# A change to a kernel

A Trainium2 kernel in raw Bass. Each change is traced through the code before it is run; then its result is given, and at the end why.

## The inputs

The reference program's inputs, by name, type and shape:

~~~text
x: float32 [32, 256, 128]
adj: float32 [32, 256, 256]
L0_gnn_w_se: float32 [3, 128]
L0_gnn_b_se: float32 [3]
L0_gnn_conv1_w: float32 [128, 128, 1]
L0_gnn_bn1_g: float32 [128]
L0_gnn_bn1_b: float32 [128]
L0_gnn_bn1_m: float32 [128]
L0_gnn_bn1_v: float32 [128]
L0_gnn_conv2_w: float32 [128, 128, 17]
L0_gnn_bn2_g: float32 [128]
L0_gnn_bn2_b: float32 [128]
L0_gnn_bn2_m: float32 [128]
L0_gnn_bn2_v: float32 [128]
L0_gnn_w_msg: float32 [128, 128]
L0_gnn_b_msg: float32 [128]
L0_gnn_w_ih: float32 [384, 256]
L0_gnn_b_ih: float32 [384]
L0_gnn_w_hh: float32 [384, 128]
L0_gnn_b_hh: float32 [384]
L1_gnn_eps: float32 [1]
L1_gnn_W1: float32 [128, 256]
L1_gnn_b1: float32 [256]
L1_gnn_W2: float32 [256, 128]
L1_gnn_b2: float32 [128]
~~~

## The kernel

This version passes the check below. Parts that the changes do not touch are left out, as marked.

~~~python
import concourse.bass as bass
from concourse import mybir
from contextlib import ExitStack
F32 = mybir.dt.float32
F32R = mybir.dt.float32r
ALU = mybir.AluOpType
ACT = mybir.ActivationFunctionType
BN_EPS = 1e-5
LN_EPS = 1e-5
def build_program(nc, x, adj, w_se, b_se, conv1_w, bn1_g, bn1_b, bn1_m, bn1_v, conv2_w, bn2_g, bn2_b, bn2_m,
                  bn2_v, w_msg, b_msg, w_ih, b_ih, w_hh, b_hh, eps, W1, b1, W2, b2, out):
    B, N, D = x.shape
    HID = W1.shape[1]
    TAPS = conv2_w.shape[2]
    P = 128
    BP = 2
    PAIRS = B // BP
    QUADS = PAIRS // 2
    M = N // 2
    T = BP * N
    TILES = T // P
    PAD = TAPS // 2
    J = N // 4
    JP = J + 5
    HP = 4 * JP
    VN = 4 * JP
    HLEN = 4 * HP + 8
    GLEN = 4 * HP + 4
    HALF = 4 * J
    AHEAD = 3
    RING, NAT_RING, T_RING = 4, 3, 5
    assert D == P and M == P and HID == 2 * P and TAPS == 17 and PAIRS % 2 == 0 and PAIRS >= 6
    ALPHAS = (1.0, 2.0, 0.5)
    LAMBDAS = tuple(1.0 / (2 * a * (a * a - b) * (a * a - c))
                    for a, b, c in ((1.0, 4.0, 0.25), (2.0, 1.0, 0.25), (0.5, 1.0, 4.0)))
    INF = 6
    def plus(a):
        return 2 * a
    def minus(a):
        return 2 * a + 1
# ... lines 41 to 48 left out
    SW = P + 4
# ... lines 50 to 54 left out
    with ExitStack() as ctx:
        def sb(name, shape, dt=F32):
            return ctx.enter_context(nc.sbuf_tensor(name, shape, dt))
        def sem(name):
            return ctx.enter_context(nc.semaphore(name))
        ps = ctx.enter_context(nc.psum_tensor("ps", [P, 8, 512], F32))
        CV, A1, DA, DB, GR, GNH, GNI, GZ = range(8)
        ident = sb("ident", [P, P])
# ... lines 63 to 68 left out
        msg_nat = sb("msg_nat", [P, D])
        se_nat = sb("se_nat", [3, D])
# ... lines 71 to 76 left out
        msgse = sb("msgse", [P, SW])
# ... lines 78 to 82 left out
        bn_scale = sb("bn_scale", [P, 2])
# ... lines 84 to 89 stand in the diff
        eps_col = sb("eps_col", [P, 1])
# ... lines 91 to 95 left out
        minus_half = sb("minus_half", [P, 2 * TILES])
# ... lines 97 to 101 left out
        x_hi = [sb(f"x_hi{k}", [P, T], F32R) for k in range(RING)]
        x_lo = [sb(f"x_lo{k}", [P, T], F32R) for k in range(RING)]
        hs = sb("hs", [P, HLEN])
        g1 = sb("g1", [P, GLEN])
# ... lines 106 to 110 left out
        m_pm = sb("m_pm", [P, 4, 2, J])
# ... lines 112 to 121 left out
        adjT = [sb(f"adjT{k}", [P, BP, 512]) for k in range(2)]
        hidden = sb("hidden", [P, 2, T])
        u_nat = [tile[:, k, :].rearrange("o (i g) -> o i g", g=4) for tile in (hidden, expd, amask) for k in range(2)]
        pool_even, pool_odd, tap_even, tap_odd = (tile[:, k, :].rearrange("o (i g) -> o i g", g=4)
                                                  for tile in adjT for k in range(2))
# ... lines 127 to 138 left out
        mean = sb("mean", [P, 2 * TILES])
# ... lines 140 to 144 left out
        neg_mean = sb("neg_mean", [P, 2 * TILES])
        x1 = sb("x1", [P, TILES, D])
# ... lines 147 to 153 left out
        conv2_loaded = sem("conv2_loaded")
# ... lines 155 to 162 left out
        msgse_turned = sem("msgse_turned")
        conv1_hi_ready = sem("conv1_hi_ready")
        conv1_split = sem("conv1_split")
        cols_ready = sem("cols_ready")
        msgse_ready = sem("msgse_ready")
# ... lines 168 to 172 left out
        ls_ready = sem("ls_ready")
# ... lines 174 to 179 left out
        u_ready = sem("u_ready")
        w_turned = sem("w_turned")
        w_hi_ready = sem("w_hi_ready")
        w_split = sem("w_split")
# ... lines 184 to 203 left out
        agg_done = sem("agg_done")
# ... lines 205 to 207 left out
        xT_ready = sem("xT_ready")
        x_hi_ready = sem("x_hi_ready")
        h1_ready = sem("h1_ready")
        xs_ready = sem("xs_ready")
        msg_ready = sem("msg_ready")
        rows_ready = sem("rows_ready")
# ... lines 214 to 216 left out
        minus_copied = sem("minus_copied")
        xc_hi_ready = sem("xc_hi_ready")
        xn_hi_ready = sem("xn_hi_ready")
        ghn_ready = sem("ghn_ready")
# ... lines 221 to 227 left out
        x_ready = sem("x_ready")
# ... lines 229 to 232 left out
        v_step = sem("v_step")
        v_ready = sem("v_ready")
        v_split = sem("v_split")
        pm_ready = sem("pm_ready")
        y_added = sem("y_added")
# ... lines 238 to 247 left out
        ln_terms = sem("ln_terms")
# ... lines 249 to 259 left out
        WHOLE, HALVES = (0, BP), ((0, 1), (1, 1))
# ... lines 261 to 264 left out
        def columns_of(piece):
            return slice(N * piece[0], N * (piece[0] + piece[1]))
        def bank_of(piece, whole, halves):
            return whole if piece == WHOLE else halves[piece[0]]
# ... lines 269 to 275 left out
        def head(i):
            return i + AHEAD if i + AHEAD < PAIRS else None
# ... lines 278 to 280 left out
            return BOTH_SLOTS if i >= 2 else LN1_SLOTS
# ... lines 282 to 288 stand in the diff
            return 1 + max(n for n, (_, first, _) in enumerate(WAVES) if first <= block_)
        def turn_bank(k):
# ... lines 291 to 297 stand in the diff
        @block.sync
# ... lines 299 to 342 left out
        def _(pool):
            pool.memset(ident[:], 0.0).then_inc(ident_zero, 1)
# ... lines 345 to 347 left out
            pool.memset(msgse[:, P + 3:SW], 0.0)
            pool.memset(hs[:], 0.0).then_inc(pads_ready, 1)
# ... lines 350 to 355 stand in the diff
            pool.memset(lr[:].bitcast(F32), 0.0).then_inc(consts_ready, 1)
# ... lines 357 to 361 left out
            pool.wait_ge(conv2_loaded, 16)
            pool.tensor_tensor(pool_even, taps[:, :, :, 0], taps[:, :, :, 2], ALU.add).then_inc(pool_taps, 1)
            pool.tensor_tensor(pool_odd, taps[:, :, :, 1], taps[:, :, :, 3], ALU.add).then_inc(pool_taps, 1)
            pool.wait_ge(pool_taps, 2)
            pool.tensor_tensor(u_nat[minus(0)], pool_even, pool_odd, ALU.subtract).then_inc(unit_ready, 1)
            pool.wait_ge(bn_var, 1)
# ... lines 368 to 378 stand in the diff
                    pool.wait_ge(lr_turned, k)
                pool.wait_ge(s_ready, k + 1)
                pool.tensor_tensor(s_sq[:], s_nat[:], s_nat[:], ALU.mult)
# ... lines 382 to 395 left out
                for at in (3, 9):
                    ins = pool.tensor_scalar(lr[:, :, S_PAD + at:S_PAD + at + 3], lo.bitcast(F32), -2.0, 0.0,
# ... lines 398 to 405 stand in the diff
                    .then_inc(ln_shift, 1)
# ... lines 407 to 438 left out
        def _(act):
            act.dma_start(conv2_nat, conv2_w).then_inc(conv2_loaded, 16)
# ... lines 441 to 444 left out
                act.dma_start(vecs[at:at + n, :], vector.rearrange("(k c) -> k c", k=n)).then_inc(vecs_loaded, 16)
# ... lines 446 to 453 stand in the diff
                if k >= 2 and k % 2 == 0:
                    act.wait_ge(v_ready, 4 * (k // 2 - 1) + 1)
                src = ps[:, conv1_bank(k), :].rearrange("c (b p m) -> c b p m", b=BP, p=2)
                for b in range(BP):
                    dst = hs[:, (at + b) * HP + PAD:(at + b) * HP + PAD + N].rearrange("c (m p) -> c p m", p=2)
                    ins = act.activation(dst, src[:, b], ACT.Relu, bias=bn_shift[:, 0:1], scale=bn_scale[:, 0:1])
                ins.then_inc(h1_ready, 1)
            def shift_x(k):
                act.wait_ge(xT_ready, k + 1)
# ... lines 463 to 466 left out
            def relu_msg(k):
                act.wait_ge(msg_added, k + 1)
                if k >= 2:
                    act.wait_ge(xn_done, k - 1)
                act.activation(msg[k % 2][:], msg_pre[:], ACT.Relu).then_inc(msg_ready, 1)
            def copy_rows(i):
                act.wait_ge(lr_turned, i + 1)
                if i >= 1:
                    act.wait_ge(dist_done, i)
                act.activation(left[:], ps[0:S_ROWS, GNH, :], ACT.Copy)
                act.activation(right[:], ps[S_PAD:S_PAD + S_ROWS, GNH, :], ACT.Copy).then_inc(rows_ready, 1)
            def exponential(i):
                act.wait_ge(dist_done, i + 1)
                if i >= 1:
                    act.wait_ge(amask_ready, i)
                act.activation(expd[:], ps[:, DA:DB + 1, :], ACT.Exp, scale=-1.0).then_inc(exp_ready, 1)
            def adj_off_diagonal(i):
                act.wait_ge(adj_diag_ready, i + 1)
                if i >= 2:
                    act.wait_ge(agg_done, i - 1)
                act.activation(adjT[i % 2][:, :, P:3 * P], ps[:, DA:DB + 1, P:3 * P], ACT.Copy)\
                    .then_inc(adj_off_ready, 1)
            def v_first(q, g):
                vs = slice(2 * g, min(2 * g + 2, 7))
                act.wait_ge(v_ready, 4 * q + g + 1)
                if q >= 1:
                    if g < 3:
                        act.wait_ge(plus_done, 3 * (q - 1) + g + 1)
                    else:
                        act.wait_ge(inf_done, q)
                act.activation(v_hi[:, vs, :], v_t[:, vs, :], ACT.Copy).then_inc(v_hi_ready, 1)
            def copy_minus(q, a):
                act.wait_ge(minus_done, 3 * q + a + 1)
                if 3 * q + a >= 1:
                    act.wait_ge(pm_ready, 3 * q + a)
                act.activation(m_minus[:], ps[:, POINT_BANK[minus(a)], 0:HALF], ACT.Copy, scale=ALPHAS[a])\
                    .then_inc(minus_copied, 1)
            def conv_first(i):
                act.wait_ge(conv_added, i // 2 + 1)
                if i >= 1:
                    act.wait_ge(z_done, i)
                act.activation(xc_hi[:], yc[(i // 2) % 2][:, i % 2, :], ACT.Relu).then_inc(xc_hi_ready, 1)
            def xn_first(i):
                act.wait_ge(xn_done, i + 1)
                act.activation(xn_hi[:], ps[:, GNI, :], ACT.Copy).then_inc(xn_hi_ready, 1)
            def gate_hidden(i):
                act.wait_ge(xgate_done, i + 1)
                act.activation(ghn[:], ps[:, GNH, :], ACT.Identity, bias=cols[:, BHH + GATE_N:BHH + GATE_N + 1])\
                    .then_inc(ghn_ready, 1)
            def gates(i):
# ... lines 517 to 521 left out
                for piece in (WHOLE,) if i + 1 < PAIRS else HALVES:
                    cs = columns_of(piece)
                    act.activation(n_t[:, cs], u[:, cs], ACT.Tanh, bias=cols[:, BIH + GATE_N:BIH + GATE_N + 1])\
                        .then_inc(n_ready, 1)
            def ln1_apply(n, ln, piece=WHOLE):
                bank = bank_of(piece, GR, (GR, GNH))
                act.wait_ge(ln_shift, ln)
                for t in tile_range(piece):
                    ins = act.activation(x1[:, t, :], ps[:, bank, t * P:(t + 1) * P], ACT.Identity,
# ... lines 531 to 537 stand in the diff
                cs = columns_of(piece)
                act.wait_ge(hidden0_done if piece == WHOLE else hidden1_done, n)
                act.activation(hidden[:, 0, cs], hidden_psum(piece, 0), ACT.Relu, bias=cols[:, B1:B1 + 1])
                act.wait_ge(hidden1_done, n)
                act.activation(hidden[:, 1, cs], hidden_psum(piece, 1), ACT.Relu, bias=cols[:, B1 + 1:B1 + 2])\
                    .then_inc(hidden_ready, 1)
            def ln2_apply(i, ln):
                act.wait_ge(ln_shift, ln)
                if i >= 2:
                    act.wait_ge(out_free[i % 2], 16 * (i // 2))
                for t in range(TILES):
                    ins = act.activation(out_tile(i)[:, t, :], y2[:, t, :], ACT.Identity,
                                         bias=shift[:, TILES + t:TILES + t + 1],
                                         scale=rstd[:, TILES + t:TILES + t + 1])
                ins.then_inc(out_ready, 1)
            def copy_wave(n):
                bank, first, blocks = WAVES[n]
                act.wait_ge(w_turned, n + 1)
                act.activation(w_hi[:, first:first + blocks, :], ps[:, bank, 0:blocks * P], ACT.Copy)\
                    .then_inc(w_hi_ready, 1)
            act.wait_ge(conv1_turned, 1)
            act.activation(conv1_hi[:], ps[:, GZ, 0:P], ACT.Copy).then_inc(conv1_hi_ready, 1)
            copy_x(0)
# ... lines 561 to 648 stand in the diff
                agg_first(PAIRS + k, HALVES[k])
            for k in range(BP):
                gin_relu(PAIRS + k, HALVES[k])
# ... lines 652 to 658 left out
            ins.then_inc(out_ready, 1)
# ... lines 660 to 666 stand in the diff
                bank, first, blocks = WAVES[n]
# ... lines 668 to 684 stand in the diff
                return tile[:, at:at + 4 * VN].rearrange("c (j s) -> c j s", s=4)[:, :, 0:n]
            def v_pair(q, a, step):
                dve.wait_ge(v_step, step)
                if q >= 1:
                    dve.wait_ge(v_split, 4 * (q - 1) + a + 1)
                dve.scalar_tensor_tensor(v_t[:, plus(a), :], ev[:, :, 0], ALPHAS[a], ev[:, :, 1],
                                         ALU.mult, ALU.add)
                dve.scalar_tensor_tensor(v_t[:, minus(a), :], ev[:, :, 0], -ALPHAS[a], ev[:, :, 1],
# ... lines 693 to 706 stand in the diff
            def v_infinite(q):
# ... lines 708 to 710 left out
                dve.scalar_tensor_tensor(at, padded(g1, 2, 1), -4.25, padded(g1, 4, 1), ALU.mult, ALU.add)\
                    .then_inc(v_step, 1)
                dve.wait_ge(v_step, STEPS * q + 6)
                dve.tensor_tensor(at, at, padded(g1, 0, 1), ALU.add).then_inc(v_ready, 1)
            def v_second(q, g):
                vs = slice(2 * g, min(2 * g + 2, 7))
                dve.wait_ge(v_hi_ready, 4 * q + g + 1)
                dve.tensor_tensor(v_lo[:, vs, :], v_t[:, vs, :], v_hi[:, vs, :].bitcast(F32), ALU.subtract)\
# ... lines 719 to 734 stand in the diff
                    dve.wait_ge(ls_ready, 1)
                dve.wait_ge(pm_ready, n)
                if a > 0:
                    dve.wait_ge(y_added, n - 1)
                pm = m_pm[:].rearrange("c b s j -> c (b s) j")
                for p1 in range(2):
                    ins = dve.scalar_tensor_tensor(sums(q, p1), pm, ls[:, p1, a:a + 1], sums(q, p1),
                                                   ALU.mult, ALU.add)
                ins.then_inc(y_added, 1)
            def conv_out_infinite(q):
                dve.wait_ge(inf_done, q + 1)
                dve.wait_ge(y_added, 3 * q + 3)
# ... lines 747 to 754 left out
            def message_out(k):
# ... lines 756 to 779 left out
            def xn_second(i):
                dve.wait_ge(xn_hi_ready, i + 1)
                dve.tensor_tensor(xn_lo[:], ps[:, GNI, :], xn_hi[:].bitcast(F32), ALU.subtract)\
                    .then_inc(xn_ready, 1)
# ... lines 784 to 797 left out
            def ln1_tiles(n, piece=WHOLE):
                bank = bank_of(piece, GR, (GR, GNH))
# ... lines 800 to 808 left out
            def join_halves(n, slots, ins):
# ... lines 810 to 816 left out
                dve.scalar_tensor_tensor(var[:, slots], var[:, slots], 1.0 / D, ln_eps[:, slots],
                                         ALU.mult, ALU.add).then_inc(ln_terms, 1)
                dve.wait_ge(ln_terms, n)
# ... lines 820 to 826 stand in the diff
            def ln2_residual(n, piece=WHOLE):
                bank, ts = bank_of(piece, A1, (GNI, GZ)), tiles_of(piece)
                dve.wait_ge(gin_done, n)
# ... lines 830 to 866 stand in the diff
            dve.tensor_scalar(b_rs[:], b_rz[:, 0:1], 0.5, None, ALU.mult)
            dve.tensor_scalar(b_zs[:], b_rz[:, 1:2], -0.5, None, ALU.mult).then_inc(setup_done, 1)
            dve.wait_ge(ident_ready, 1)
            dve.tensor_scalar(diag[:], ident[:], eps1[:, 0:1], None, ALU.mult).then_inc(eps_ready, 1)
            for i in range(PAIRS):
                q, even = i // 2, i % 2 == 0
                ahead = q + 1 if not even and q + 1 < QUADS else None
                if i >= 1:
                    state_out(i - 1)
                if i == 0:
                    split_wave(5)
                    split_wave(6)
# ... lines 879 to 899 stand in the diff
                        split_wave(8)
# ... lines 901 to 911 stand in the diff
                        v_second(q + 1, 0)
# ... lines 913 to 922 stand in the diff
                        v_second(ahead, 2)
                        v_infinite(ahead)
                        v_second(ahead, 3)
# ... lines 926 to 932 stand in the diff
                dve.wait_ge(n_ready, PAIRS + k)
                dve.wait_ge(z_tanh, PAIRS)
                last_x = xT[(PAIRS - 1) % T_RING]
                dve.tensor_tensor(d[:, cs], last_x[:, cs], n_t[:, cs], ALU.subtract).then_inc(last_d_ready, 1)
                dve.wait_ge(last_d_ready, 1 + k)
                dve.scalar_tensor_tensor(d[:, cs], z_t[:, cs], 1.0, d[:, cs], ALU.add, ALU.mult)\
                    .then_inc(e_ready, 1)
# ... lines 940 to 948 stand in the diff
            join_halves(TAIL_LN2_WHOLE, LN2_SLOTS, ins)
# ... lines 950 to 961 left out
        def _(pe):
# ... lines 963 to 977 left out
            def point_minus(q, a):
                i = 2 * q + (0 if a == 2 else -1)
                if q == 0:
                    pe.wait_ge(w_split, max(wave_of(FIRST[minus(a)]), wave_of(W16)))
# ... lines 982 to 989 stand in the diff
            def point_plus(q, a):
                i = 2 * q + (-1 if a == 0 else 0)
                if q == 0:
                    pe.wait_ge(w_split, wave_of(FIRST[plus(a)]))
                if a == 0 and i < 0:
                    pe.wait_ge(h1_ready, 3)
                elif a == 0 and i >= 1:
# ... lines 997 to 1002 stand in the diff
            def point_infinite(q):
                if q == 0:
                    pe.wait_ge(w_split, wave_of(FIRST[INF]))
                pe.wait_ge(v_split, 4 * q + 4)
                pe.wait_ge(ghn_ready, 2 * q + 1)
                point(q, INF).then_inc(inf_done, 1)
            def turn_wave(n):
                bank, first, blocks = WAVES[n]
# ... lines 1011 to 1025 left out
            def turn_x(k):
# ... lines 1027 to 1037 left out
            def point_bank_free(i):
                if i == 0:
                    pe.wait_ge(pm_ready, 1)
                if i % 2 == 0:
                    pe.wait_ge(minus_copied, 3 * (i // 2) + 3)
# ... lines 1043 to 1045 left out
                    pe.wait_ge(w_ready, i)
            def first_conv(k):
# ... lines 1048 to 1055 stand in the diff
                pe.matmul(dst, conv1_lo[:], hi, start=False, stop=True).then_inc(conv1_done, 1)
# ... lines 1057 to 1063 stand in the diff
                    pe.wait_ge(msg_added, 2)
# ... lines 1065 to 1075 left out
            def turn_lr(i):
# ... lines 1077 to 1085 stand in the diff
                for t in range(TILES):
                    ins = pe.transpose(ps[:, GNH, t * P:(t + 1) * P], lr[:, t, :].bitcast(F32), ident[:])
                ins.then_inc(lr_turned, 1)
            def distances(i):
                pe.wait_ge(rows_ready, i + 1)
# ... lines 1091 to 1108 left out
            def x_gates(i):
                hi, lo = x_hi[i % RING], x_lo[i % RING]
                pe.wait_ge(rows_ready, i + 1)
                if i >= 1:
# ... lines 1113 to 1118 stand in the diff
                if i >= 1:
# ... lines 1120 to 1130 left out
            def batch_products(piece, bank, stationary, moving):
                for k in range(piece[0], piece[0] + piece[1]):
                    for t in range(2):
                        ins = pe.matmul(ps[:, bank, k * N:(k + 1) * N], stationary[:, 2 * k + t, :],
                                        moving[:, k, t * N:(t + 1) * N], start=(t == 0), stop=(t == 1))
                return ins
# ... lines 1137 to 1143 stand in the diff
                batch_products(WHOLE, GNI, msg[i % 2], amask).then_inc(xn_done, 1)
            def turn_y(n, piece=WHOLE):
                bank = bank_of(piece, GR, (GR, GNH))
# ... lines 1147 to 1150 left out
            def aggregate(n, i, piece=WHOLE):
# ... lines 1152 to 1154 left out
                if piece == WHOLE:
                    if head(i + 1) is not None:
                        pe.wait_ge(x_ready, head(i + 1) + 1)
                    elif i >= 1:
                        pe.wait_ge(y2_ready, i)
# ... lines 1160 to 1166 stand in the diff
                pe.wait_ge(h_ready, n)
# ... lines 1168 to 1178 left out
            def gin_out(n, piece=WHOLE):
                bank = bank_of(piece, A1, (GNI, GZ))
                pe.wait_ge(hidden_ready, n)
                pe.wait_ge(h_ready, n)
                for t in tile_range(piece):
                    for h in range(2):
                        ins = pe.matmul(ps[:, bank, t * P:(t + 1) * P], hidden[:, h, t * P:(t + 1) * P],
                                        gin2[:, h, :], start=(h == 0), stop=(h == 1))
                ins.then_inc(gin_done, 1)
            pe.wait_ge(ident_ready, 1)
            pe.wait_ge(conv1_loaded, 16)
            pe.transpose(ps[:, GZ, 0:P], conv1_nat[:], ident[:]).then_inc(conv1_turned, 1)
            turn_x(0)
            pe.wait_ge(vecs_loaded, 16 * 11)
            pe.transpose(ps[:, CV, 0:VECS], vecs[:], ident[0:VECS, 0:VECS]).then_inc(vecs_turned, 1)
            turn_x(1)
# ... lines 1195 to 1244 stand in the diff
                    point_plus(ahead, 0)
# ... lines 1246 to 1251 left out
                if i == 0:
                    pe.wait_ge(w_split, 6)
                    turn_wave(7)
# ... lines 1255 to 1283 stand in the diff
                gin_hidden(PAIRS + k, PAIRS - 1, HALVES[k])
            for k in range(BP):
                gin_out(PAIRS + k, HALVES[k])
# ... lines 1287 to 1306 left out
~~~

## The check

Each version is built for the chip and then run in the instruction-level simulator with its race detector on. The run must end, and the outputs must be finite and agree with the reference within bounds. A version can fail by a data race, a semaphore race, a deadlock, NaN or inf, wrong values, a read of memory that it has not written, or a refusal by the build. The simulator fills memory that was never written with NaN and refuses most reads of bytes that still belong to an earlier tile.

## Change 1, to the kernel above

~~~diff
--- before.py
+++ after.py
@@ -84,6 +84,7 @@
         bn_shift = sb("bn_shift", [P, 2])
         bn_t = sb("bn_t", [P, 2])
         ls = sb("ls", [P, 2, 3])
+        lambdas = sb("lambdas", [P, 2, 3])
         b_rz = sb("b_rz", [P, 2])
         b_rs = sb("b_rs", [P, 1])
         b_zs = sb("b_zs", [P, 1])
@@ -282,7 +283,7 @@
         TAIL_LN1 = [PAIRS + k for k in range(BP)]
         TAIL_LN2_WHOLE = PAIRS + BP
         TAIL_LN2 = [PAIRS + BP + 1 + k for k in range(BP)]
-        WAVES = [(DA, 0, 4), (DB, 4, 4), (CV, 8, 4), (GR, 12, 4), (GZ, 16, 4), (GR, 20, 4), (GZ, 24, 4),
+        WAVES = [(CV, 0, 4), (GZ, 4, 4), (GR, 8, 4), (GNH, 12, 4), (GZ, 16, 4), (GR, 20, 4), (GZ, 24, 4),
                  (GR, 28, 4), (A1, 32, 3), (GR, 35, 3)]
         assert sum(n for _, _, n in WAVES) == BLOCKS
         def wave_of(block_):
@@ -291,7 +292,9 @@
             return {1: GNH}.get(k, A1)
         POINT_BANK = {minus(0): CV, plus(0): GNI, minus(1): GNH, plus(1): CV, minus(2): GNI, plus(2): CV, INF: GNH}
         def conv1_bank(k):
-            return {1: GR}.get(k, GNI)
+            if k < AHEAD:
+                return GR if k == 1 else GNI
+            return CV if k % 2 == 0 else GNI
         def out_tile(i):
             return out_nat[i % 2]
         block = ctx.enter_context(nc.Block())
@@ -350,6 +353,9 @@
             pool.memset(zeros[:], 0.0)
             pool.memset(ln_eps[:, LN1_SLOTS], 4 * LN_EPS)
             pool.memset(ln_eps[:, LN2_SLOTS], LN_EPS)
+            for a in range(3):
+                pool.memset(lambdas[:, 0, a:a + 1], LAMBDAS[a])
+                pool.memset(lambdas[:, 1, a:a + 1], LAMBDAS[a] * ALPHAS[a] ** 2)
             pool.memset(minus_half[:], -0.5).then_inc(consts_ready, 1)
             for dst, vector in ((bse_row, b_se), (bmsg_row, b_msg), (b2_row, b2), (eps_col, eps)):
                 pool.dma_start(dst[:], vector.partition_broadcast(P)).then_inc(rows_loaded, 16)
@@ -368,11 +374,8 @@
             pool.tensor_tensor(bn_r[:], bn_t[:], minus_half[:, 0:2], ALU.pow).then_inc(bn_rsqrt, 1)
             pool.tensor_tensor(u_nat[plus(0)], pool_even, pool_odd, ALU.add).then_inc(unit_ready, 1)
             pool.wait_ge(bn_ready, 1)
-            for a in range(3):
-                pool.tensor_scalar(ls[:, 0, a:a + 1], bn_scale[:, 1:2], LAMBDAS[a], 0.0, ALU.mult, ALU.add)
-                ins = pool.tensor_scalar(ls[:, 1, a:a + 1], bn_scale[:, 1:2], LAMBDAS[a] * ALPHAS[a] ** 2, 0.0,
-                                         ALU.mult, ALU.add)
-            ins.then_inc(ls_ready, 1)
+            pool.tensor_tensor(ls[:].rearrange("c p a -> c (p a)"), bn_scale[:, 1:2].to_broadcast([P, 6]),
+                               lambdas[:].rearrange("c p a -> c (p a)"), ALU.mult).then_inc(ls_ready, 1)
             def build_lr(k):
                 hi, lo = lr[:, :, 0:3], lr[:, :, 6:9]
                 if k >= 1:
@@ -398,8 +401,9 @@
                                              ALU.mult, ALU.add)
                 ins.then_inc(lr_built, 1)
             def scale_shift(n, slots):
+                pool.wait_ge(ln_terms, n)
+                pool.tensor_tensor(neg_mean[:, slots], mean[:, slots], minus_half[:, slots], ALU.mult)
                 pool.wait_ge(ln_var, n)
-                pool.tensor_tensor(neg_mean[:, slots], mean[:, slots], minus_half[:, slots], ALU.mult)
                 pool.tensor_tensor(rstd[:, slots], var[:, slots], minus_half[:, slots], ALU.pow).then_inc(ln_rstd, 1)
                 pool.wait_ge(ln_rstd, n)
                 pool.tensor_tensor(shift[:, slots], neg_mean[:, slots], rstd[:, slots], ALU.mult)\
@@ -446,8 +450,8 @@
             def copy_x(k):
                 bank = turn_bank(k)
                 act.wait_ge(x_turned, k + 1)
+                act.activation(x_hi[k % RING][:], ps[:, bank, :], ACT.Copy).then_inc(x_hi_ready, 1)
                 act.activation(xT[k % T_RING][:], ps[:, bank, :], ACT.Copy).then_inc(xT_ready, 1)
-                act.activation(x_hi[k % RING][:], ps[:, bank, :], ACT.Copy).then_inc(x_hi_ready, 1)
             def first_conv_out(k):
                 at = 2 * (k % 2)
                 act.wait_ge(conv1_done, k + 1)
@@ -531,7 +535,7 @@
                                          bias=shift[:, t:t + 1], scale=rstd[:, t:t + 1])
                 ins.then_inc(x1_ready, 1)
             def agg_first(n, piece=WHOLE):
-                bank, cs = bank_of(piece, A1, (A1, CV)), columns_of(piece)
+                bank, cs = bank_of(piece, A1, (CV, A1)), columns_of(piece)
                 act.wait_ge(agg_done, n)
                 act.activation(h_hi[:, cs], ps[:, bank, cs], ACT.Copy).then_inc(h_hi_ready, 1)
             def gin_relu(n, piece=WHOLE):
@@ -561,88 +565,90 @@
             act.wait_ge(vecs_turned, 1)
             act.activation(cols[:], ps[:, CV, 0:VECS], ACT.Copy).then_inc(cols_ready, 1)
             copy_x(1)
-            copy_wave(0)
             act.wait_ge(bn_ready, 1)
             act.wait_ge(pads_ready, 1)
             first_conv_out(0)
+            copy_wave(0)
             first_conv_out(1)
+            act.wait_ge(msgse_turned, 1)
+            act.activation(msgse[:, 0:P + 3], ps[:, GZ, 0:P + 3], ACT.Copy).then_inc(msgse_ready, 1)
             copy_wave(1)
             copy_wave(2)
+            copy_x(2)
             v_first(0, 0)
-            act.wait_ge(msgse_turned, 1)
-            act.activation(msgse[:, 0:P + 3], ps[:, GZ, 2 * P:3 * P + 3], ACT.Copy).then_inc(msgse_ready, 1)
+            relu_msg(0)
+            copy_wave(3)
             shift_x(0)
             shift_x(1)
-            copy_x(2)
-            copy_wave(3)
             first_conv_out(2)
+            copy_rows(0)
             v_first(0, 1)
-            relu_msg(0)
+            copy_wave(4)
             copy_minus(0, 0)
-            copy_wave(4)
             relu_msg(1)
             shift_x(2)
             copy_minus(0, 1)
             for i in range(PAIRS):
                 q, even = i // 2, i % 2 == 0
                 ahead = q + 1 if not even and q + 1 < QUADS else None
-                copy_rows(i)
                 if i == 0:
                     copy_wave(5)
                     copy_wave(6)
+                else:
+                    copy_rows(i)
+                if ahead is not None:
+                    copy_minus(ahead, 0)
+                exponential(i)
                 if head(i) is not None:
                     copy_x(head(i))
+                if i == 0:
+                    v_first(0, 2)
+                if even:
+                    copy_minus(q, 2)
+                else:
+                    conv_first(i)
+                if i >= 1:
+                    ln1_apply(i, i)
+                adj_off_diagonal(i)
+                if i == 0:
+                    v_first(0, 3)
+                if head(i) is not None:
+                    first_conv_out(head(i))
+                if i == 0:
+                    copy_wave(7)
+                    copy_wave(8)
                 if ahead is not None:
-                    copy_minus(ahead, 0)
-                if i == 0:
-                    v_first(0, 2)
-                exponential(i)
+                    v_first(ahead, 1)
+                    xn_first(i)
+                    gate_hidden(i)
+                else:
+                    gate_hidden(i)
+                    xn_first(i)
+                if i >= 2:
+                    ln2_apply(i - 2, i)
+                if 1 <= i < PAIRS - 1:
+                    agg_first(i)
+                if i == 0:
+                    copy_wave(9)
                 if head(i) is not None:
                     shift_x(head(i))
-                if not even:
+                if even:
                     conv_first(i)
-                else:
-                    copy_minus(q, 2)
-                adj_off_diagonal(i)
-                if i == 0:
-                    v_first(0, 3)
-                    copy_wave(7)
-                    copy_wave(8)
-                if i >= 1:
-                    ln1_apply(i, i)
-                gate_hidden(i)
-                if head(i) is not None:
-                    first_conv_out(head(i))
-                if even:
-                    if i >= 2:
-                        ln2_apply(i - 2, i)
-                    if i >= 1:
-                        agg_first(i)
-                    if i == 0:
-                        copy_wave(9)
-                    xn_first(i)
-                    conv_first(i)
-                    if i >= 1:
-                        gin_relu(i)
-                    if q + 1 < QUADS:
-                        v_first(q + 1, 0)
-                else:
-                    agg_first(i)
-                    xn_first(i)
-                    if ahead is not None:
-                        v_first(ahead, 1)
+                if 1 <= i < PAIRS - 1:
                     gin_relu(i)
-                    if i >= 2:
-                        ln2_apply(i - 2, i)
-                    if ahead is not None:
-                        copy_minus(ahead, 1)
-                        v_first(ahead, 2)
-                        v_first(ahead, 3)
+                if even and q + 1 < QUADS:
+                    v_first(q + 1, 0)
+                if ahead is not None:
+                    copy_minus(ahead, 1)
+                    v_first(ahead, 2)
+                    v_first(ahead, 3)
                 if i == 0:
                     act.wait_ge(setup_done, 1)
                 gates(i)
                 if message(i) is not None:
                     relu_msg(message(i))
+            agg_first(PAIRS - 1)
+            gin_relu(PAIRS - 1)
             for k in range(BP):
                 ln1_apply(PAIRS + k, TAIL_LN1[k], HALVES[k])
             for k in range(BP):
@@ -660,7 +666,7 @@
         @block.vector
         def _(dve):
             def split_x(k):
-                dve.wait_ge(x_hi_ready, k + 1)
+                dve.wait_ge(xT_ready, k + 1)
                 dve.tensor_tensor(x_lo[k % RING][:], ps[:, turn_bank(k), :], x_hi[k % RING][:].bitcast(F32),
                                   ALU.subtract).then_inc(x_ready, 1)
             def split_wave(n):
@@ -668,17 +674,18 @@
                 dve.wait_ge(w_hi_ready, n + 1)
                 dve.tensor_tensor(w_lo[:, first:first + blocks, :], ps[:, bank, 0:blocks * P],
                                   w_hi[:, first:first + blocks, :].bitcast(F32), ALU.subtract).then_inc(w_split, 1)
-            def weights_at(a):
+            def weight_parts(a):
                 alpha = ALPHAS[a]
                 taps = conv2_nat[:, :, 0:16].rearrange("o i (g b) -> o i g b", b=4)
                 dve.scalar_tensor_tensor(tap_even, taps[:, :, :, 2], alpha ** 2, taps[:, :, :, 0],
                                          ALU.mult, ALU.add)
                 dve.scalar_tensor_tensor(tap_odd, taps[:, :, :, 3], alpha ** 2, taps[:, :, :, 1],
                                          ALU.mult, ALU.add).then_inc(tap_terms, 1)
+            def weights_at(a):
                 dve.wait_ge(tap_terms, a)
-                dve.scalar_tensor_tensor(u_nat[minus(a)], tap_odd, -alpha, tap_even,
+                dve.scalar_tensor_tensor(u_nat[minus(a)], tap_odd, -ALPHAS[a], tap_even,
                                          ALU.mult, ALU.add).then_inc(u_ready, 1)
-                dve.scalar_tensor_tensor(u_nat[plus(a)], tap_odd, alpha, tap_even,
+                dve.scalar_tensor_tensor(u_nat[plus(a)], tap_odd, ALPHAS[a], tap_even,
                                          ALU.mult, ALU.add).then_inc(u_ready, 1)
             STEPS = 6
             def padded(tile, at, n=2):
@@ -693,14 +700,16 @@
                                          ALU.mult, ALU.add).then_inc(v_ready, 1)
             def v_unit_first(q):
                 dve.wait_ge(h1_ready, 2 * q + 2)
-                dve.tensor_tensor(g1[:], hs[:, 2:2 + GLEN], hs[:, 0:GLEN], ALU.subtract).then_inc(v_step, 1)
                 dve.scalar_tensor_tensor(ev[:], padded(hs, 2), -4.25, padded(hs, 4), ALU.mult, ALU.add)\
                     .then_inc(v_step, 1)
-                dve.wait_ge(v_step, STEPS * q + 2)
+                dve.wait_ge(v_step, STEPS * q + 1)
                 dve.tensor_tensor(ev[:], ev[:], padded(hs, 0), ALU.add).then_inc(v_step, 1)
+            def v_differences(q):
+                dve.tensor_tensor(g1[:], hs[:, 2:2 + GLEN], hs[:, 0:GLEN], ALU.subtract).then_inc(v_step, 1)
             def v_unit_last(q):
-                v_pair(q, 0, STEPS * q + 3)
+                v_pair(q, 0, STEPS * q + 2)
             def v_other(q, a):
+                dve.wait_ge(v_step, STEPS * q + 3)
                 dve.scalar_tensor_tensor(ev[:], padded(g1, 0), -0.25 if a == 1 else -4.0, padded(g1, 2),
                                          ALU.mult, ALU.add).then_inc(v_step, 1)
                 v_pair(q, a, STEPS * q + 3 + a)
@@ -719,16 +728,17 @@
                     .then_inc(v_split, 1)
             def sums(q, p1):
                 return yc[q % 2][:].rearrange("c k (g j s) -> c (k g) j s", g=2 * BP, s=2)[:, :, :, p1]
-            def conv_out(q, a):
+            def conv_pair(q, a):
                 n = 3 * q + a + 1
-                alpha = ALPHAS[a]
                 m_plus = ps[:, POINT_BANK[plus(a)], 0:HALF].rearrange("c (b j) -> c b j", b=4)
                 m_min = m_minus[:].rearrange("c (b j) -> c b j", b=4)
                 dve.wait_ge(minus_copied, n)
                 dve.wait_ge(plus_done, n)
-                dve.scalar_tensor_tensor(m_pm[:, :, 0, :], m_min, -1.0 / alpha, m_plus, ALU.mult, ALU.add)
-                dve.scalar_tensor_tensor(m_pm[:, :, 1, :], m_plus, alpha, m_min, ALU.mult, ALU.add)\
+                dve.scalar_tensor_tensor(m_pm[:, :, 0, :], m_min, -1.0 / ALPHAS[a], m_plus, ALU.mult, ALU.add)
+                dve.scalar_tensor_tensor(m_pm[:, :, 1, :], m_plus, ALPHAS[a], m_min, ALU.mult, ALU.add)\
                     .then_inc(pm_ready, 1)
+            def conv_sum(q, a):
+                n = 3 * q + a + 1
                 if a == 0:
                     dve.wait_ge(xs_ready, 2 * q + 2)
                 if n == 1:
@@ -820,7 +830,7 @@
                 dve.scalar_tensor_tensor(var[:, slots], sq[:, slots], 0.25, var[:, slots], ALU.mult, ALU.add)\
                     .then_inc(ln_var, 1)
             def agg_second(n, piece=WHOLE):
-                bank, cs = bank_of(piece, A1, (A1, CV)), columns_of(piece)
+                bank, cs = bank_of(piece, A1, (CV, A1)), columns_of(piece)
                 dve.wait_ge(h_hi_ready, n)
                 dve.tensor_tensor(h_lo[:, cs], ps[:, bank, cs], h_hi[:, cs].bitcast(F32), ALU.subtract)\
                     .then_inc(h_ready, 1)
@@ -830,37 +840,41 @@
                 dve.wait_ge(x1b_ready, n)
                 dve.tensor_tensor(y2[:, ts], ps[:, bank, :].rearrange("c (t f) -> c t f", t=TILES)[:, ts],
                                   x1b[:, ts], ALU.add).then_inc(y2_ready, 1)
+            dve.wait_ge(conv2_loaded, 16)
+            weight_parts(1)
             dve.wait_ge(conv1_hi_ready, 1)
             dve.tensor_tensor(conv1_lo[:], ps[:, GZ, 0:P], conv1_hi[:].bitcast(F32), ALU.subtract)\
                 .then_inc(conv1_split, 1)
+            weights_at(1)
             split_x(0)
             dve.wait_ge(cols_ready, 1)
             bn = cols[:, 0:8].rearrange("c (n k) -> c n k", n=2)
             dve.tensor_scalar(bn_t[:], bn[:, :, 0], BN_EPS, None, ALU.add).then_inc(bn_var, 1)
-            split_x(1)
             dve.wait_ge(bn_rsqrt, 1)
             dve.tensor_tensor(bn_scale[:], bn[:, :, 1], bn_r[:], ALU.mult).then_inc(bn_scaled, 1)
             dve.wait_ge(bn_scaled, 1)
             dve.tensor_tensor(bn_t[:], bn[:, :, 3], bn_scale[:], ALU.mult).then_inc(bn_mean, 1)
             dve.wait_ge(bn_mean, 1)
             dve.tensor_tensor(bn_shift[:], bn[:, :, 2], bn_t[:], ALU.subtract).then_inc(bn_ready, 1)
-            dve.wait_ge(conv2_loaded, 16)
-            weights_at(1)
+            split_x(1)
             split_wave(0)
             v_unit_first(0)
             v_unit_last(0)
+            message_out(0)
             split_wave(1)
             split_wave(2)
             v_second(0, 0)
             split_x(2)
+            v_differences(0)
             v_other(0, 1)
             split_wave(3)
             v_second(0, 1)
-            message_out(0)
-            weights_at(2)
-            conv_out(0, 0)
             split_wave(4)
             message_out(1)
+            conv_pair(0, 0)
+            weight_parts(2)
+            weights_at(2)
+            conv_sum(0, 0)
             dve.tensor_tensor(b_rz[:], cols[:, BIH:BIH + 2], cols[:, BHH:BHH + 2], ALU.add)
             dve.tensor_scalar(eps1[:], eps_col[:], 1.0, None, ALU.add).then_inc(bias_summed, 1)
             dve.wait_ge(bias_summed, 1)
@@ -879,21 +893,22 @@
                     v_other(0, 2)
                 if i >= 2:
                     ins = ln2_tiles(i - 1, range(TILES), TILES)
-                if head(i) is not None:
-                    split_x(head(i))
                 if i >= 1:
                     ins = ln1_tiles(i)
                     join_halves(i, ln_slots(i), ins)
+                if head(i) is not None:
+                    split_x(head(i))
                 if i == 0:
                     v_second(0, 2)
                     v_infinite(0)
                 if even:
-                    conv_out(q, 1)
+                    conv_pair(q, 1)
                 elif ahead is not None:
-                    conv_out(ahead, 0)
+                    conv_pair(ahead, 0)
                 mask(i)
                 adj_diagonal(i)
                 if even:
+                    conv_sum(q, 1)
                     if i == 0:
                         v_second(0, 3)
                         split_wave(7)
@@ -901,11 +916,14 @@
                         split_wave(9)
                     if q + 1 < QUADS:
                         v_unit_first(q + 1)
+                    conv_pair(q, 2)
+                    xn_second(i)
+                    conv_sum(q, 2)
                     if i >= 1:
                         agg_second(i)
-                    conv_out(q, 2)
                     conv_out_infinite(q)
-                    xn_second(i)
+                    if q + 1 < QUADS:
+                        v_differences(q + 1)
                     conv_second(i)
                     if q + 1 < QUADS:
                         v_unit_last(q + 1)
@@ -913,10 +931,13 @@
                 else:
                     if ahead is not None:
                         v_other(ahead, 1)
-                    agg_second(i)
                     xn_second(i)
                     if ahead is not None:
                         v_second(ahead, 1)
+                    if i + 1 < PAIRS:
+                        agg_second(i)
+                    if ahead is not None:
+                        conv_sum(ahead, 0)
                     conv_second(i)
                     if ahead is not None:
                         v_other(ahead, 2)
@@ -926,7 +947,7 @@
                 new_gate(i)
                 if message(i) is not None:
                     message_out(message(i))
-                if i >= 1:
+                if 1 <= i < PAIRS - 1:
                     ln2_residual(i)
             for k in range(BP):
                 cs = columns_of(HALVES[k])
@@ -940,9 +961,11 @@
                 dve.wait_ge(e_ready, PAIRS + k)
                 dve.scalar_tensor_tensor(yT[:, cs], last_x[:, cs], 4.0, d[:, cs], ALU.mult, ALU.subtract)\
                     .then_inc(y_ready, 1)
+            agg_second(PAIRS - 1)
             for k in range(BP):
                 ins = ln1_tiles(PAIRS + k, HALVES[k])
                 join_halves(TAIL_LN1[k], tiles_of(HALVES[k]), ins)
+            ln2_residual(PAIRS - 1)
             for k in range(BP):
                 agg_second(PAIRS + k, HALVES[k])
             ins = ln2_tiles(PAIRS - 1, range(TILES), TILES)
@@ -982,8 +1005,11 @@
                 pe.wait_ge(v_split, 4 * q + a + 1)
                 if a == 0 and q >= 1:
                     pe.wait_ge(pm_ready, 3 * q)
-                elif a == 1 and i >= 0:
-                    pe.wait_ge(ghn_ready, i + 1)
+                elif a == 1:
+                    if i >= 0:
+                        pe.wait_ge(ghn_ready, i + 1)
+                    else:
+                        pe.wait_ge(rows_ready, 1)
                 elif a == 2 and i >= 1:
                     pe.wait_ge(w_ready, i)
                 point(q, minus(a)).then_inc(minus_done, 1)
@@ -997,6 +1023,8 @@
                     pe.wait_ge(w_ready, i)
                 elif a == 1:
                     pe.wait_ge(minus_copied, 3 * q + 1)
+                    if q >= 1 and 2 * q + 2 < PAIRS:
+                        pe.wait_ge(h1_ready, 2 * q + 3)
                 elif a == 2:
                     pe.wait_ge(pm_ready, 3 * q + 2)
                 point(q, plus(a)).then_inc(plus_done, 1)
@@ -1048,8 +1076,10 @@
                 pe.wait_ge(x_ready, k + 1)
                 if k >= 2:
                     pe.wait_ge(h1_ready, 1 if k == 2 else k)
-                if k - AHEAD >= 0:
+                if k - AHEAD >= 0 and k % 2 == 1:
                     point_bank_free(k - AHEAD)
+                elif k - AHEAD >= 0 and k // 2 < QUADS:
+                    pe.wait_ge(minus_copied, 3 * ((k - AHEAD + 1) // 2) + 1)
                 dst, hi, lo = ps[:, conv1_bank(k), :], x_hi[k % RING][:], x_lo[k % RING][:]
                 pe.matmul(dst, conv1_hi[:], hi, start=True, stop=False)
                 pe.matmul(dst, conv1_hi[:], lo, start=False, stop=False)
@@ -1057,7 +1087,6 @@
             def messages(k):
                 if k == 0:
                     pe.wait_ge(msgse_ready, 1)
-                    pe.wait_ge(w_split, 2)
                 elif k == 1:
                     pe.wait_ge(msg_added, 1)
                 elif k == 2:
@@ -1077,9 +1106,12 @@
                 pe.wait_ge(lr_built, i + 1)
                 if i == 0:
                     pe.wait_ge(x_ready, 2)
+                    pe.wait_ge(w_split, 4)
                 else:
                     pe.wait_ge(ghn_ready, i)
-                if i % 2 == 0:
+                if i == 0:
+                    pass
+                elif i % 2 == 0:
                     pe.wait_ge(minus_copied, 3 * (i // 2) + 2)
                 else:
                     pe.wait_ge(conv_added, i // 2 + 1)
@@ -1113,6 +1145,7 @@
                     pe.wait_ge(z_tanh, i)
                 else:
                     pe.wait_ge(w_split, 7)
+                    pe.wait_ge(minus_copied, 2)
                 gate_product(GNH, FROM_X, GATE_N, hi, lo, True, True).then_inc(xgate_done, 1)
                 gate_product(GZ, FROM_X, GATE_Z, hi, lo, True, False)
             def x_reset_gate(i):
@@ -1137,7 +1170,7 @@
             def neighbours(i):
                 pe.wait_ge(msg_ready, i + 1)
                 pe.wait_ge(amask_ready, i + 1)
-                if head(i) is not None:
+                if i % 2 == 0 and head(i) is not None:
                     pe.wait_ge(h1_ready, head(i) + 1)
                 else:
                     point_bank_free(i)
@@ -1160,7 +1193,7 @@
                 else:
                     pe.wait_ge(y2_ready, PAIRS - 1)
                     pe.wait_ge(conv_added, QUADS)
-                batch_products(piece, bank_of(piece, A1, (A1, CV)), x1, adjT[i % 2]).then_inc(agg_done, 1)
+                batch_products(piece, bank_of(piece, A1, (CV, A1)), x1, adjT[i % 2]).then_inc(agg_done, 1)
             def gin_hidden(n, i, piece=WHOLE):
                 cs = columns_of(piece)
                 pe.wait_ge(gin_split, 1)
@@ -1195,50 +1228,53 @@
             pe.wait_ge(conv1_split, 1)
             first_conv(0)
             pe.wait_ge(unit_ready, 1)
+            pe.wait_ge(cols_ready, 1)
             turn_wave(0)
             first_conv(1)
             pe.wait_ge(msg_loaded, 16 * 2)
-            pe.transpose(ps[:, GZ, 2 * P:3 * P], msg_nat[:], ident[:])
-            pe.transpose(ps[:, GZ, 3 * P:3 * P + 3], se_nat[:], ident[0:3, 0:3]).then_inc(msgse_turned, 1)
+            pe.transpose(ps[:, GZ, 0:P], msg_nat[:], ident[:])
+            pe.transpose(ps[:, GZ, P:P + 3], se_nat[:], ident[0:3, 0:3]).then_inc(msgse_turned, 1)
+            messages(0)
             pe.wait_ge(unit_ready, 2)
             turn_wave(1)
             pe.wait_ge(conv2_loaded, 16)
             pe.wait_ge(hh_loaded, 16)
-            pe.wait_ge(cols_ready, 1)
+            pe.wait_ge(h1_ready, 2)
             turn_wave(2)
             turn_x(2)
             pe.wait_ge(u_ready, 1)
-            pe.wait_ge(h1_ready, 2)
+            pe.wait_ge(x_ready, 2)
             turn_wave(3)
+            point_minus(0, 0)
             first_conv(2)
-            point_minus(0, 0)
-            messages(0)
+            messages(1)
+            turn_lr(0)
             point_plus(0, 0)
             pe.wait_ge(u_ready, 2)
-            pe.wait_ge(msgse_ready, 1)
+            pe.wait_ge(w_split, 2)
             turn_wave(4)
-            messages(1)
             point_minus(0, 1)
             for i in range(PAIRS):
                 q, even = i // 2, i % 2 == 0
                 ahead = q + 1 if not even and q + 1 < QUADS else None
-                turn_lr(i)
-                if head(i) is not None:
-                    turn_x(head(i))
+                if i >= 1:
+                    turn_lr(i)
+                if i == 0:
+                    pe.wait_ge(u_ready, 3)
+                    pe.wait_ge(w_split, 3)
+                    turn_wave(5)
+                    pe.wait_ge(u_ready, 4)
+                    pe.wait_ge(w_split, 5)
+                    turn_wave(6)
                 if even:
-                    if i == 0:
-                        pe.wait_ge(u_ready, 3)
-                        pe.wait_ge(w_split, 4)
-                        turn_wave(5)
-                        pe.wait_ge(u_ready, 4)
-                        pe.wait_ge(w_split, 5)
-                        turn_wave(6)
                     point_plus(q, 1)
                 elif ahead is not None:
                     point_minus(ahead, 0)
                 if i >= 1:
                     turn_y(i)
                 distances(i)
+                if head(i) is not None:
+                    turn_x(head(i))
                 if even:
                     point_minus(q, 2)
                 elif ahead is not None:
@@ -1255,29 +1291,31 @@
                     pe.wait_ge(ih_loaded, 16)
                     pe.wait_ge(x_ready, AHEAD + 1)
                     turn_wave(8)
-                if i >= 1:
+                neighbours(i)
+                if 1 <= i < PAIRS - 1:
                     aggregate(i, i - 1)
                 if even:
                     point_infinite(q)
                 if i == 0:
                     pe.wait_ge(w_split, 8)
                     turn_wave(9)
-                neighbours(i)
-                if i >= 1:
-                    gin_hidden(i, i)
-                if i == 0:
                     pe.wait_ge(w_split, 10)
                 x_reset_gate(i)
                 if ahead is not None:
                     point_minus(ahead, 1)
+                if 1 <= i < PAIRS - 1:
+                    gin_hidden(i, i)
                 nmp_gates(i)
                 conv_gates(i)
                 if message(i) is not None:
                     messages(message(i))
-                if i >= 1:
+                if 1 <= i < PAIRS - 1:
                     gin_out(i)
+            aggregate(PAIRS - 1, PAIRS - 2)
             for k in range(BP):
                 turn_y(PAIRS + k, HALVES[k])
+            gin_hidden(PAIRS - 1, PAIRS - 1)
+            gin_out(PAIRS - 1)
             for k in range(BP):
                 aggregate(PAIRS + k, PAIRS - 1, HALVES[k])
             for k in range(BP):
~~~

### Trace

1. Hunks in order.
- New SBUF `lambdas` [P,2,3].
- `WAVES` 0 to 3 move from DA, DB, CV, GR to CV, GZ, GR, GNH.
- `conv1_bank` gives CV for even k >= 4.
- Pool memsets `lambdas`; `ls` becomes one `tensor_tensor`.
- `scale_shift` computes `neg_mean` after `ln_terms`.
- `copy_x` writes `x_hi` before `xT`; `split_x` waits `xT_ready`.
- Tail aggregation uses (CV, A1).
- The ACT prologue, loop and tail are reordered.
- `weights_at` is split into `weight_parts` and `weights_at`; `conv_out` into `conv_pair` and `conv_sum`.
- `v_unit_first` loses the `g1` write, which moves to `v_differences`; the `v_step` waits change.
- The DVE prologue, loop and tail are reordered.
- PE waits change in `point_minus`, `point_plus`, `first_conv`, `messages`, `turn_lr`, `x_gates` and `neighbours`; the PE order changes too.

2. `lambdas`: are the memsets complete before Pool's multiply reads them? They precede `pool_taps` increments on the same Pool queue, and `pool.wait_ge(pool_taps, 2)` stands before the read. Each core takes its instructions in order, so the later completion covers the memsets. `bn_scale` is covered by `bn_ready`. The flattened order (p a) matches on both sides: entry 0..2 is LAMBDAS[a], 3..5 is LAMBDAS[a]*ALPHAS[a]**2. The broadcast is a step-0 SBUF read of width 6, in a legal form.

3. `copy_x`/`split_x`: could ACT and DVE read the turn bank together? ACT is strict FIFO, and `xT` is now its last read of the bank. `dve.wait_ge(xT_ready, k + 1)` follows both, so `x_hi` is complete as well.

4. `neg_mean` early: DVE's `ln_terms` increment sits on the `var` operation, after the mean work in lines 810 to 816, which are left out. The subsequent `ln_rstd` wait on Pool covers `neg_mean` before `shift`. Nothing printed speaks against it.

5. CV for convolution 1: k=4 runs at i=1. `point_minus(1,0)` writes CV, and `first_conv(4)` waits `minus_copied` 3*((4-3+1)//2)+1 = 4, exactly the copy of that point. Next in CV is `point_plus(1,1)` at i=2, waiting `h1_ready` 2*1+3 = 5, which is the fifth `first_conv_out`, k=4. For k=5, i=2, the bank is GNI and `point_bank_free(2)` waits `minus_copied` 6, the copy of minus(2). These close.

6. Prologue banks. GZ: conv1, then msgse at 0:P+3, then wave 1; `conv1_split` and the `msgse_ready` wait in `messages(0)` separate them. GR: `h1_ready` 2 before wave 2. GNH: `x_ready` 2 before wave 3, `w_split` 4 before `turn_lr(0)`, and `rows_ready` 1 before `point_minus(0,1)`. CV: `cols_ready` before wave 0. Each has its wait.

7. Prologue progress: ACT goes `first_conv_out(0)`, wave 0, `first_conv_out(1)`, msgse, waves 1 and 2, `copy_x(2)`, `v_first(0,0)`, `relu_msg(0)`. DVE's `message_out(0)` needs `messages(0)`, which needs msgse. `split_x(2)` needs `copy_x(2)`, which needs `turn_x(2)` behind wave 2. No cycle shows.

8. `v_step` counts, q=0: `v_unit_first` increments to 1, waits 1, increments to 2; `v_unit_last` waits 2; `v_differences` makes 3; `v_other(0,1)` waits 3, makes 4 and `v_pair` waits 4; a=2 makes 5 and waits 5; `v_infinite` makes 6 and waits 6. Values agree.

9. `g1` now reads `hs` later. Who may overwrite `hs`, and on what wait? `first_conv_out(k)` writes `hs` with `at = 2 * (k % 2)`, guarded for even k >= 2 by `act.wait_ge(v_ready, 4 * (k // 2 - 1) + 1)`. For k=2 that is `v_ready` >= 1. `v_ready` 1 comes from `v_unit_last(0)`. Before the change the `g1` subtraction preceded it on DVE. Now the DVE order is `v_unit_first(0)`, `v_unit_last(0)`, `message_out(0)`, `split_wave(1)`, `split_wave(2)`, `v_second(0, 0)`, `split_x(2)`, `v_differences(0)`. The guard no longer covers the read `hs[:, 2:2 + GLEN]`.

10. Does another chain order them? ACT before `first_conv_out(2)` needs `copy_x(2)`, `v_first(0,0)`, `relu_msg(0)` (`msg_added` 1), `copy_wave(3)` (`w_turned` 4), and `shift_x(0)`, `shift_x(1)`. `conv1_done` 3 needs PE `first_conv(2)`: `x_ready` 3, from `split_x(2)`, the instruction just before `v_differences(0)`; and `h1_ready` 1. PE earlier passes `turn_wave(3)` (`u_ready` 1, `x_ready` 2) and `point_minus(0,0)` (`v_split` 1, from `v_second(0,0)`). All these DVE increments come before `v_differences(0)`.

11. One remaining link: `point_minus(0,0)` waits `w_split` for `FIRST[minus(0)]` and `W16`. A value of 4 would order it, since `split_wave(3)` follows `v_differences(0)`. The definitions of those blocks are left out. Waves 0 and 1 follow `unit_ready`, wave 3 follows `u_ready` 1 (four blocks of minus(1)), and wave 2 follows `conv2_loaded` and `hh_loaded`, which fits W16 with three hidden-gate blocks. That makes the wait 3, met by `split_wave(2)`, again before the read. `shift_x` has left-out waits, but its printed need is only `xT_ready`.

12. Overlap: `first_conv_out(2)` writes columns from HP*0+PAD, and `v_differences(0)` reads nearly all of `hs`. The increment on `split_x(2)` says nothing of the next DVE instruction's reads. So ACT's write and DVE's read are unordered. If the write came first, `g1` would hold pair 2 in place of pair 0.

13. Later quads: `v_differences(q + 1)` stands before `v_unit_last(q + 1)`, so `v_ready` 4(q+1)+1 covers it. The fault is in the prologue only.

14. Tail: piece 0 goes to CV and piece 1 to A1, consistently in `aggregate`, `agg_first` and `agg_second`. The last round's `agg_first`, `agg_second` and `gin_relu` move together on ACT and DVE. Nothing further is found in the printed part.

15. The fault met first is the unordered write-after-read on `hs` between ACT and DVE. The real timing may often be benign, but the race detector is expected to report it. The doubt lies in W16's wave and the left-out lines.

Verdict before the run: it fails with a data race (chance of passing: 10 in 100).

### Result

The version failed with a data race.

~~~text
RaceCondition: Single-core race (core 0)
WRITE(hs) without proper synchronization with prior op READ(hs) which is DVE instruction #23, but this WRITE is only synchronized with DVE instructions through #22.
Prior Instruction I-1719 : DVE TensorTensor out=[dt.float32@g1_set:[[1108, 128], [1, 1108]]] in=[dt.float32@hs_set+2:[[1112, 128], [1, 1108]], dt.float32@hs_set:[[1112, 128], [1, 1108]]] op=AluOpType.subtract  update:S[v_step]++1
Current Instruction I-693 : ACT Activation wait:S[v_ready]>=1 out=[dt.float32@hs_set+8:[[1112, 128], [1, 2], [2, 128]]] in=[dt.float32@ps_set+3072:[[4096, 128], [1, 256]], dt.float32@bn_shift_set:[[2, 128], [1, 1]], dt.float32@bn_scale_set:[[2, 128], [1, 1]], 0] func=ActivationFunctionType.Relu 
~~~

## Trying a fix

Step 9 of the trace found it: I-1719, DVE #23, is `v_differences(0)` reading `hs`. I-693 is `first_conv_out(2)`, whose `v_ready` >= 1 precedes that read. Its ordering reaches only #22. Moving the read before `v_unit_last(0)` restores the guard without another wait.

~~~diff
--- before.py
+++ after.py
@@ -860,4 +860,5 @@
             split_wave(0)
             v_unit_first(0)
+            v_differences(0)
             v_unit_last(0)
             message_out(0)
@@ -866,5 +867,4 @@
             v_second(0, 0)
             split_x(2)
-            v_differences(0)
             v_other(0, 1)
             split_wave(3)
~~~

The first `v_ready` increment now follows the `g1` subtraction in DVE order, as in the later quads, so it covers the `hs` read. `v_step` still reaches 3 before `v_other(0, 1)`; the early third increment follows the two counted by `v_unit_last(0)`. No buffer or wait is added. The remaining risk is a second race or a deadlock in the widely reordered loop or tail, where left-out waits cannot be checked. Chance of passing: 77 in 100.

The patched version failed with a data race.

~~~text
RaceCondition: Single-core race (core 0)
WRITE(m_pm) without proper synchronization with prior op READ(m_pm) which is DVE instruction #643, but this WRITE is only synchronized with DVE instructions through #639.
Prior Instruction I-2899 : DVE TensorScalarPtr out=[dt.float32@yc1_set+1:[[1024, 128], [2, 512]]] in=[dt.float32@m_pm_set:[[512, 128], [1, 512]], dt.float32@ls_set+4:[[6, 128], [1, 1]], dt.float32@yc1_set+1:[[1024, 128], [2, 512]]] op0=AluOpType.mult reverse0=False op1=AluOpType.add reverse1=False apply_transpose=False is_tensor_scalar_addr=False is_scalar_tensor_tensor=True is_tensor_tensor_scan=False negate_second_output=False  update:S[y_added]++1
[cut]
~~~

### A second try, on top of the first

The first cause held: the `hs` race is gone and another that it hid shows. The prior operation I-2899, DVE #643, reads `m_pm` with `ls_set+4`, so it is `conv_sum` for a = 1, p1 = 1 of an odd quad (`yc1`). The write's own line is cut; likely it is `conv_pair(q, 2)`, synchronized through #639 only. The change runs `conv_sum(q, 1)` shortly before `conv_pair(q, 2)`. While a next quad exists, the `v_step` wait in `v_unit_first(q + 1)` lies between and covers the read. In the last quad that call is skipped, leaving no wait on `y_added`. The repair must make the pair wait for the preceding sum. Inside `conv_pair` this also guards `conv_pair(q, 1)`; for a = 0, `conv_out_infinite` already waits `y_added` 3q+3.

~~~diff
--- before.py
+++ after.py
@@ -735,4 +735,6 @@
                 dve.wait_ge(minus_copied, n)
                 dve.wait_ge(plus_done, n)
+                if a > 0:
+                    dve.wait_ge(y_added, n - 1)
                 dve.scalar_tensor_tensor(m_pm[:, :, 0, :], m_min, -1.0 / ALPHAS[a], m_plus, ALU.mult, ALU.add)
                 dve.scalar_tensor_tensor(m_pm[:, :, 1, :], m_plus, ALPHAS[a], m_min, ALU.mult, ALU.add)\
~~~

`y_added` reaches n - 1 exactly when the previous `conv_sum` completes its second read, so both rewrites of `m_pm` then follow it. That sum always stands earlier in DVE order, and its inputs come before this pair, so the wait adds no cycle. No increment changes. The run of the first patch got to DVE #643, far into the loop, which leaves mainly the last pair and the reordered tail as places for another hidden race. Chance of passing: 80 in 100.

The patched version passed the check.

The run confirms that both reported races are gone from the build and simulation; nothing was run on a chip. The patch removes both reports. The line of the write to `m_pm` is cut from the message; that it is `conv_pair(q, 2)` rests on the printed code, where `conv_pair` alone writes `m_pm`. Both sides of that race are then on the Vector engine, and nothing here shows that a chip would let the later write overtake the read, so the second patch is shown to be needed only by the check. The first patch gives up one part of the change: in the prologue the `g1` subtraction again stands ahead of `v_unit_last(0)`. `conv_pair` now holds its writes until the preceding sum is done, so the `y_added` wait that stays in `conv_sum` repeats it and could go. No other printed place needs mending.

## Why change 1 failed

Engines order only through semaphores, and unsynchronised access to the same memory is a hazard: that is the Trainium skill's overview, and it decides the race on `hs`. Before the change the subtraction stood in `v_unit_first`, ahead of the first `v_ready` increment, so the guard in `first_conv_out` covered it. A chip has nothing to hold the write back either; whether the timing would corrupt `g1` was not run.

The race on `m_pm` rests on the check's rule that an overwrite on the Vector engine needs a wait or an explicit drain which covers that engine's earlier read; queue order alone does not count. Before the change `conv_out(q, 1)` stood ahead of `adj_diagonal(i)`, and `agg_second(i)` stood between it and `conv_out(q, 2)`. Its `h_hi_ready` comes from ACT after `adj_off_diagonal(i)`, which waits `adj_diag_ready`, likely raised by `adj_diagonal(i)`, whose lines are left out. If so, that chain covered the sum. The change put `conv_sum(q, 1)` behind `adj_diagonal(i)` and `agg_second(i)` behind `conv_sum(q, 2)`.

The trace in hindsight. The forecast was right, and by the real cause of the first fault. Step 9 decided it, and step 10 placed the last ordered DVE instruction at `split_x(2)`. Step 11 inferred the wave of `W16` from left-out lines; the result settles that no wait there, nor a left-out one of `shift_x`, orders the read. Step 4 leaned on left-out lines 810 to 816, and the patched version keeps that early `neg_mean`. Step 13 holds for `hs`: the later quads had `v_differences` before `v_unit_last`. The trace did not find the second fault: step 1 lists the split of `conv_out`, but no step follows `m_pm` through it.

To carry over. When a compute instruction's read is moved later on its engine, find every later overwrite of the bytes read, on another engine or, for this check, on the same one, and check that some wait ahead of it, direct or through a chain, still rests on an increment that comes with or after the moved read, by a compute instruction of the reading engine or on or behind an explicit drain of it (for an overwrite on the same engine the drain alone serves), in the prologue, in the loop and in its last round, where a skipped call may have held the only wait.
